# A change to a kernel

A Trainium2 kernel in raw Bass for eight cores. Each change is traced through the code before it is run; then its result is given, and at the end why.

## The inputs

From the reference program:

~~~python
kernel_name = 'mk_prb_d1_jaxref_1024_7d342d'
def setup_inputs(seed: int = 0):
    np.random.seed(seed)
    _w = jnp.asarray
    def _L0_attn_setup():
        import jax, jax.numpy as jnp
        import numpy as np
        _PAIRS = [(0, 1), (0, 2), (0, 3), (1, 2), (1, 3), (2, 3)]
        _J6 = jnp.array([[0, 0, 0, 0, 0, 1], [0, 0, 0, 0, -1, 0], [0, 0, 0, 1, 0, 0], [0, 0, 1, 0, 0, 0], [0, -1, 0, 0, 0, 0], [1, 0, 0, 0, 0, 0]], dtype=jnp.float32)
        _SCALE = 6.0 ** (-0.5)
        def exterior(p1, p2):
            parts = [p1[..., i] * p2[..., j] - p1[..., j] * p2[..., i] for i, j in _PAIRS]
            L = jnp.stack(parts, axis=-1)
            n = jnp.maximum(jnp.linalg.norm(L, axis=-1, keepdims=True), 1e-12)
            return L / n
        key = jax.random.key(seed)
        ks = jax.random.split(key, 9)
        B, T, D, H = (2, 2048, 1024, 16)
        s = D ** (-0.5)
        return {'x': jax.random.normal(ks[0], (B, T, D), dtype=jnp.float32), 'W1_q': jax.random.normal(ks[1], (4 * H, D), dtype=jnp.float32) * s, 'W2_q': jax.random.normal(ks[2], (4 * H, D), dtype=jnp.float32) * s, 'W1_k': jax.random.normal(ks[3], (4 * H, D), dtype=jnp.float32) * s, 'W2_k': jax.random.normal(ks[4], (4 * H, D), dtype=jnp.float32) * s, 'W_v': jax.random.normal(ks[5], (D, D), dtype=jnp.float32) * s, 'b_v': jnp.zeros((D,), dtype=jnp.float32), 'W_out': jax.random.normal(ks[6], (D, D), dtype=jnp.float32) * s, 'b_out': jnp.zeros((D,), dtype=jnp.float32)}
    _L0_attn_in = _L0_attn_setup()
    def _L0_ffn_setup():
        import jax, jax.numpy as jnp
        import numpy as np
        OUT_FEATURES = 512
        IN_FEATURES = 512
        def _unfold_tt(G1, G2):
            W = jnp.einsum('abcd,cefg->abefdg', G1, G2)
            return W.reshape(OUT_FEATURES, IN_FEATURES)
        key = jax.random.key(seed)
        ks = jax.random.split(key, 5)
        std = np.sqrt(2.0 / IN_FEATURES).astype(np.float32)
        x = jax.random.normal(ks[0], (8, 4096, 2 * IN_FEATURES), dtype=jnp.float32)
        G1_R = jax.random.uniform(ks[1], (1, 32, 4, 32), jnp.float32, -std, std)
        G2_R = jax.random.uniform(ks[2], (4, 16, 1, 16), jnp.float32, -std, std)
        G1_I = jax.random.uniform(ks[3], (1, 32, 4, 32), jnp.float32, -std, std)
        G2_I = jax.random.uniform(ks[4], (4, 16, 1, 16), jnp.float32, -std, std)
        bias_real = jnp.zeros((OUT_FEATURES,), jnp.float32)
        bias_imag = jnp.zeros((OUT_FEATURES,), jnp.float32)
        return {'x': x, 'G1_R': G1_R, 'G2_R': G2_R, 'G1_I': G1_I, 'G2_I': G2_I, 'bias_real': bias_real, 'bias_imag': bias_imag}
    _L0_ffn_in = _L0_ffn_setup()
    _d = {
        "L0_attn_x": _L0_attn_in["x"],
        "L0_attn_W1_q": _L0_attn_in["W1_q"],
        "L0_attn_W2_q": _L0_attn_in["W2_q"],
        "L0_attn_W1_k": _L0_attn_in["W1_k"],
        "L0_attn_W2_k": _L0_attn_in["W2_k"],
        "L0_attn_W_v": _L0_attn_in["W_v"],
        "L0_attn_b_v": _L0_attn_in["b_v"],
        "L0_attn_W_out": _L0_attn_in["W_out"],
        "L0_attn_b_out": _L0_attn_in["b_out"],
        "L0_ffn_G1_R": _L0_ffn_in["G1_R"],
        "L0_ffn_G2_R": _L0_ffn_in["G2_R"],
        "L0_ffn_G1_I": _L0_ffn_in["G1_I"],
        "L0_ffn_G2_I": _L0_ffn_in["G2_I"],
        "L0_ffn_bias_real": _L0_ffn_in["bias_real"],
        "L0_ffn_bias_imag": _L0_ffn_in["bias_imag"],
    }
    _x0 = _d["L0_attn_x"]
    _d["L0_attn_x"] = jax.random.normal(jax.random.fold_in(jax.random.key(seed), 1), (32, 2048, 1024), dtype=_x0.dtype)
    del _x0
    return _d
~~~

## The kernel

This version passes the check below. Lines that stand in the diff are not repeated here, as marked.

~~~python
import numpy as np
from collections import deque
from contextlib import ExitStack
import concourse.bass as bass
import concourse.mybir as mybir
from concourse.bass import AP
from concourse.bass_utils import run_bass_kernel_spmd
F32 = mybir.dt.float32
BF16 = mybir.dt.bfloat16
AF = mybir.ActivationFunctionType
OP = mybir.AluOpType
AX = mybir.AxisListType
NB = 4
T = 2048
D = 1024
H = 16
CH = 4
NCH = 4
RING = 20
SCALE = 6.0 ** (-0.5)
LN2 = 0.6931471805599453
COMP = [3, 2, 0, 1]
class Sem:
    def __init__(self, stack, nc, name):
        self.h = stack.enter_context(nc.semaphore(name))
        self.n = 0
        self.had = {}
    def inc(self, instr, k=1):
        instr.then_inc(self.h, k)
        self.n += k
        return self.n
    def wait(self, eng, n):
        if n > self.had.get(id(eng), 0):
            eng.wait_ge(self.h, n)
            self.had[id(eng)] = n
def view(t, off, dims, p0=0, np_=128):
    a = t[:]
    row = a.ap[0][0]
    return AP(a.tensor, a.offset + p0 * row + off, [[row, np_]] + [list(d) for d in dims])
def dview(a, off, dims):
    return AP(a.tensor, a.offset + off, [list(d) for d in dims])
def build(nb=NB):
    nc = bass.Bass("TRN2", target_bir_lowering=False, dynamic_dma_scratch_size=4096)
    def din(name, shape):
        return nc.dram_tensor(name, list(shape), F32, kind="ExternalInput").ap()
    x_d = din("x", [nb * T, D])
    wqk_d = din("wqkT", [D, 256])
    wv_d = din("wvT", [D, D])
    wo_d = din("woP", [D, D])
# ... lines 50 to 60 stand in the diff
        return st.enter_context(nc.sbuf_tensor(name, [128, cols], dtype))
    with st:
        wqk = sb("wqk", 8 * 256, BF16)
        wv = sb("wv", 8 * 1024, BF16)
        wo = sb("wo", 8 * 1024, BF16)
        wr = sb("wr", 4 * 512, BF16)
        wi = sb("wi", 4 * 512, BF16)
        wn = sb("wn", 4 * 512, BF16)
        xnT = [sb(f"xnT{i}", CH * 1024, BF16) for i in range(4)]
        vt = sb("vt", RING * 1024, BF16)
        fk = sb("fk", RING * 512, BF16)
        fq = [sb(f"fq{i}", 4 * 512, BF16) for i in range(2)]
        oT = [sb(f"oT{i}", 8 * 512, BF16) for i in range(2)]
        ex = [sb(f"ex{i}", 4 * 512, BF16) for i in range(3)]
        xst = [sb(f"xst{i}", D, F32) for i in range(3)]
        xb = [sb(f"xb{i}", D, F32) for i in range(2)]
        xnb = [sb(f"xnb{i}", D, BF16) for i in range(2)]
        fpad = sb("fpad", 2 * 1024, BF16)
        qks = sb("qks", 8 * 96, F32)
        ua = sb("ua", 4 * 96, F32)
        ub = sb("ub", 4 * 96, F32)
        n2 = sb("n2", 64, F32)
        rn = sb("rn", 64, F32)
# ... lines 84 to 94 stand in the diff
            return st.enter_context(nc.psum_tensor(name, [128, cols], F32))
        S = ps("S", 2048)
        OA = ps("OA", 512)
        OB = ps("OB", 512)
        DN = ps("DN", 512)
        F = ps("F", 512)
        def sem(name):
            return Sem(st, nc, "sem_" + name)
        tS, vS, sS, gS = sem("t"), sem("v"), sem("s"), sem("g")
        d_wqk, d_wv, d_wo, d_c = sem("wqk"), sem("wv"), sem("wo"), sem("c")
        d_tri, d_g2, d_b = sem("tri"), sem("g2"), sem("b")
        d_x = [sem(f"x{i}") for i in range(3)]
        d_xt = [sem(f"xt{i}") for i in range(2)]
        d_f = sem("f")
        d_xb = [sem(f"xb{i}") for i in range(2)]
        d_y = [sem(f"y{i}") for i in range(2)]
# ... lines 111 to 124 stand in the diff
        acc_free = [0, 0]
# ... lines 126 to 150 stand in the diff
                vS.wait(SY, x_used[s])
                d_x[s].inc(SY.dma_start(xst[s][:], x_d[t * 128:(t + 1) * 128, :]), 16)
        def ln_stats(t):
            s, q = t % 3, stat[t % 2]
            d_x[s].wait(VE, 16 * (t // 3 + 1))
# ... lines 156 to 212 stand in the diff
                return view(qks, v * 96 + slot * 16, [[192, 4], [16, 3], [1, 16]])
            def one3(v):
                return view(qks, v * 96, [[192, 4], [0, 3], [1, 16]])
            def first(t, half):
                return view(t, half * 48, [[96, 4], [1, 48]])
            def first3(t, half):
                return view(t, half * 48, [[96, 4], [16, 3], [1, 16]])
            def products():
                vS.wait(VE, f_tok)
                vS.inc(VE.tensor_tensor(first(ua, 0), plane(0, 2, 3), plane(1, 3, 3), OP.mult))
                vS.inc(VE.tensor_tensor(first(ub, 0), plane(0, 3, 3), plane(1, 2, 3), OP.mult))
                vS.inc(VE.tensor_tensor(first3(ua, 1), plane3(0, 1), one3(1), OP.mult))
                vS.inc(VE.tensor_tensor(first3(ub, 1), one3(0), plane3(1, 1), OP.mult))
            def squares():
                vS.wait(VE, vS.n)
                vS.inc(VE.tensor_tensor(ua[:], ua[:], ub[:], OP.subtract))
                vS.wait(VE, vS.n)
                vS.inc(VE.tensor_tensor(ub[:], ua[:], ua[:], OP.mult))
            got = []
            def norms():
                vS.wait(VE, vS.n)
                vS.inc(VE.tensor_reduce(view(n2, 0, [[16, 4], [1, 16]]),
# ... lines 235 to 248 stand in the diff
                    return view(ua, off, [[192, 2], [1, 16], [16, n]])
                def rnb(side, n):
                    return view(rn, side * 16, [[32, 2], [1, 16], [0, n]])
                vS.inc(VE.tensor_tensor(heads(0, 6), comps(0, 6), rnb(0, 6), OP.mult))
# ... lines 253 to 261 stand in the diff
                for j in range(2):
                    t = t0 + j
                    d_f.inc(SY.dma_start_transpose(
                        view(fq[c % 2], (t % CH) * 128, [[512, 4], [1, 128]]),
                        fpad[:, j * 1024:j * 1024 + 512]), 16)
# ... lines 267 to 281 stand in the diff
                                start=(kc == 0), stop=(kc == 7))
                if kc == 7:
                    tS.inc(ins)
                yield 1.0
            tS.wait(VE, tS.n)
# ... lines 287 to 295 stand in the diff
            if t < 2:
                vS.wait(SY, outb_in[0])
            d_xb[s].inc(SY.dma_start(xb[s][:], x_d[t * 128:(t + 1) * 128, :]), 16)
            d_xb[s].wait(GE, d_xb[s].n)
            vS.wait(GE, outb_in[0])
            for h in range(2):
# ... lines 302 to 311 stand in the diff
                          start=(kc == 0), stop=False)
                yield 1.0
            vS.wait(TE, o_in[c])
            d_wo.wait(TE, 64)
            for gs in range(8):
                o = gs * 512 + (t % CH) * 128
                ins = TE.matmul(F[:], oT[c % 2][:, o:o + 128],
                                wo[:, gs * 1024 + half * 512:gs * 1024 + half * 512 + 512],
                                start=False, stop=(gs == 7))
                if gs == 7:
                    tS.inc(ins)
                yield 1.0
            tS.wait(VE, tS.n)
# ... lines 325 to 379 stand in the diff
                                    start=(k == 0), stop=(k == 15))
                    if k == 15:
                        tS.inc(ins)
                    yield 1.0
                cols = slice(half * 512, half * 512 + 512)
                d_b.wait(VE, 32)
# ... lines 386 to 427 stand in the diff
                sS.wait(TE, acc_free[1])
            e = ex[i % 3]
            for part, acc in enumerate((OA, OB, DN)):
                for m in range(4):
                    o = (t % RING) * 1024 + (4 * g + m) * 64 + part * 32
                    ins = TE.matmul(acc[32 * m:32 * m + 32, off:512],
                                    ones[:, 0:32] if part == 2 else vt[:, o:o + 32],
# ... lines 435 to 571 stand in the diff
        for s in range(2):
            d_y[s].wait(SY, d_y[s].n)
    return nc
def kernel(L0_attn_x, L0_attn_W1_q, L0_attn_W2_q, L0_attn_W1_k, L0_attn_W2_k,
           L0_attn_W_v, L0_attn_b_v, L0_attn_W_out, L0_attn_b_out,
           L0_ffn_G1_R, L0_ffn_G2_R, L0_ffn_G1_I, L0_ffn_G2_I,
           L0_ffn_bias_real, L0_ffn_bias_imag):
    def f32(a):
        return np.asarray(a, dtype=np.float32)
    x = np.ascontiguousarray(f32(L0_attn_x))
    sides = [(f32(L0_attn_W1_q), f32(L0_attn_W2_q)), (f32(L0_attn_W1_k), f32(L0_attn_W2_k))]
    cols = [m.reshape(H, 4, D)[:, i, :] for side in sides for m in side for i in COMP]
    wqkT = np.ascontiguousarray(np.concatenate(cols, axis=0).T)
    wvT = np.ascontiguousarray(f32(L0_attn_W_v).T)
    feat = np.array([(4 * g + m) * 64 + s * 32 + d
                     for g in range(4) for s in range(2) for m in range(4) for d in range(32)])
    woP = np.ascontiguousarray(f32(L0_attn_W_out).T[feat])
# ... lines 589 to 603 stand in the diff
        m = dict(shared)
        m["x"] = np.ascontiguousarray(x[core * NB:(core + 1) * NB].reshape(NB * T, D))
        in_maps.append(m)
    res = run_bass_kernel_spmd(nc, in_maps, core_ids=list(range(8)))
    return np.concatenate([np.asarray(r["y"], dtype=np.float32).reshape(NB, T, D) for r in res.results], axis=0)
~~~

## The check

Each version is built for the chip and then run in the instruction-level simulator with its race detector on. The run must end, and the outputs must be finite and agree with the reference within bounds. A version can fail by a data race, a semaphore race, a deadlock, NaN or inf, wrong values, a read of memory that it has not written, or a refusal by the build. The simulator fills memory that was never written with NaN and refuses most reads of bytes that still belong to an earlier tile. The race detector takes semaphore waits and drains, with what follows from them, as order. Queue order serves between TensorE's matmuls and transposes, except in the row-tile case below; on another engine it does not order a compute instruction's write after an earlier compute instruction's read, whatever the distance. It also counts as data races, when nothing orders them, two engines on one PSUM bank and 32-partition quadrant, reads included; two matmuls from different row tiles of one tiling mode into one bank and quadrant; and two Pool instructions in which different Q7 cores both read or both write the same 16 partitions, the cores being counted from each operand's start partition. A wait on an engine's compute instruction covers its earlier compute instructions. Most reads of SBUF or PSUM bytes last written under another tensor's name are refused, padding included.

## Change 1, to the kernel above

~~~diff
--- before.py
+++ after.py
@@ -50,11 +50,9 @@
     bv_d = din("bvP", [128, 8])
     bout_d = din("bout", [D])
     bri_d = din("bri", [D])
-    g1_d = din("g1t", [2, 128, 32])
-    g2_d = din("g2c", [2, 4, 256])
-    del_d = din("c_delta", [128, 32])
-    tri_d = din("c_tri", [128, 128])
-    cv_d = din("c_vec", [128, 2])
+    g1_d = din("g1x", [2, 32, 128])
+    g2_d = din("g2x", [2, 16, 64])
+    tri_d = din("c_tri", [128, 256])
     y_d = nc.dram_tensor("y", [nb * T, D], F32, kind="ExternalOutput").ap()
     st = ExitStack()
     def sb(name, cols, dtype):
@@ -84,11 +82,9 @@
         stat = [sb(f"stat{i}", 16, F32) for i in range(2)]
         rden = sb("rden", 512, F32)
         outb = sb("outb", D, F32)
-        tri = sb("tri", 128, BF16)
+        tri = sb("tri", 256, BF16)
         ones = sb("ones", 32, BF16)
         cvec = sb("cvec", 2, F32)
-        delta = sb("delta", 32, F32)
-        g1s = sb("g1s", 64, F32)
         bvs = sb("bvs", 8, F32)
         bvh = sb("bvh", 16, BF16)
         def ps(name, cols):
@@ -111,14 +107,17 @@
         TE, VE, SE, GE, SY = nc.tensor, nc.vector, nc.scalar, nc.gpsimd, nc.sync
         NT = nb * T // 128
         NC = NT // CH
-        f_free = [("v", 0)]
+        f_free = [0]
         x_used = [0, 0, 0]
         xt_in = {}
+        xnb_free = [None, None]
         xt_used = {}
         f_in = {}
+        fpad_free = [None]
         v_in = {}
         o_in = {}
         o_used = {}
+        q_used = [0, 0]
         kv_used = {}
         s_free = [0, 0]
         ex_free = [0, 0, 0]
@@ -126,25 +125,28 @@
         xb_in = [0, 0]
         outb_in = [0]
         ffn_in = [0]
-        for i in range(3):
-            d_x[i].inc(SY.dma_start(xst[i][:], x_d[i * 128:(i + 1) * 128, :]), 16)
-        d_c.inc(SY.dma_start(cvec[:], cv_d), 16)
-        d_c.inc(SY.dma_start(delta[:], del_d), 16)
-        d_c.inc(SY.dma_start(bvs[:], bv_d), 16)
-        for ri in range(2):
-            d_c.inc(SY.dma_start(g1s[:, ri * 32:(ri + 1) * 32], g1_d[ri]), 16)
-        g2s = [xb[0][:, 0:256], xb[0][:, 256:512]]
+        def wait_for(eng, token):
+            if token is not None:
+                token[0].wait(eng, token[1])
+        ident = tri[:, 128:256]
+        d_tri.inc(GE.dma_start(tri[:], tri_d), 16)
         d_wqk.inc(GE.dma_start(view(wqk, 0, [[256, 8], [1, 256]]),
                                dview(wqk_d, 0, [[256, 128], [128 * 256, 8], [1, 256]])), 16)
-        d_tri.inc(GE.dma_start(tri[:], tri_d), 16)
-        for q in range(4):
-            d_wv.inc(GE.dma_start(view(wv, q * 2048, [[1024, 2], [1, 1024]]),
-                                  dview(wv_d, q * 256 * 1024, [[1024, 128], [128 * 1024, 2], [1, 1024]])), 16)
+        for half in range(2):
+            for q in range(2):
+                d_wv.inc(GE.dma_start(view(wv, q * 4096 + half * 512, [[1024, 4], [1, 512]]),
+                                      dview(wv_d, q * 512 * 1024 + half * 512,
+                                            [[1024, 128], [128 * 1024, 4], [1, 512]])), 16)
         for q in range(4):
             d_wo.inc(GE.dma_start(view(wo, q * 2048, [[1024, 2], [1, 1024]]),
                                   dview(wo_d, q * 256 * 1024, [[1024, 128], [128 * 1024, 2], [1, 1024]])), 16)
+        for i in range(3):
+            d_x[i].inc(SY.dma_start(xst[i][:], x_d[i * 128:(i + 1) * 128, :]), 16)
+        vS.inc(VE.memset(cvec[:, 0:1], 1e-5))
+        vS.inc(VE.memset(cvec[:, 1:2], 20 * LN2))
         vS.inc(VE.memset(ones[:], 1.0))
         vS.inc(VE.memset(fpad[:], 0.0))
+        consts = vS.n
         def load_x(t):
             s = t % 3
             if t >= 3:
@@ -156,57 +158,90 @@
             vS.inc(VE.bn_stats(q[:, 0:6], xst[s][:, 0:512]))
             vS.inc(VE.bn_stats(q[:, 6:12], xst[s][:, 512:1024]))
             vS.wait(VE, vS.n)
-            vS.inc(VE.bn_aggr(q[:, 12:14], q[:, 0:12]))
-            vS.wait(SE, vS.n)
-            d_c.wait(SE, 80)
+            return vS.inc(VE.bn_aggr(q[:, 12:14], q[:, 0:12]))
+        def ln_rstd(t, stats):
+            q = stat[t % 2]
+            vS.wait(SE, max(stats, consts))
             sS.inc(SE.activation(q[:, 14:15], q[:, 13:14], AF.Ln, bias=cvec[:, 0:1]))
             sS.wait(SE, sS.n)
-            sS.inc(SE.activation(q[:, 15:16], q[:, 14:15], AF.Exp, scale=-0.5))
-            return sS.n
-        def ln_apply(t, rstd):
+            return sS.inc(SE.activation(q[:, 15:16], q[:, 14:15], AF.Exp, scale=-0.5))
+        def ln_apply(t, rstd, on_pe=False):
             s, q, u = t % 3, stat[t % 2], t % 2
             c = t // CH
             sS.wait(VE, rstd)
-            if t >= 2:
-                d_xt[u].wait(VE, 16 * (t // 2))
+            wait_for(VE, xnb_free[u])
             x_used[s] = vS.inc(VE.tensor_scalar(xnb[u][:], xst[s][:], q[:, 12:13], q[:, 15:16],
                                                 OP.subtract, OP.mult))
+            if on_pe:
+                transpose_x(t)
+                return
             vS.wait(SY, x_used[s])
             if c >= 4:
                 tS.wait(SY, xt_used[c - 4])
             dst = view(xnT[c % 4], (t % CH) * 1024, [[128, 8], [1, 128]])
-            xt_in[t] = (u, d_xt[u].inc(SY.dma_start_transpose(dst, xnb[u][:]), 16))
-        def ln_pieces(t):
+            xt_in[t] = xnb_free[u] = (d_xt[u], d_xt[u].inc(SY.dma_start_transpose(dst, xnb[u][:]), 16))
+        def ln_pieces(t, then):
             got = []
-            return [lambda: got.append(ln_stats(t)), lambda: ln_apply(t, got[0])]
-        def wait_f():
-            eng, n = f_free[0]
-            (vS if eng == "v" else sS).wait(TE, n)
+            def apply():
+                ln_apply(t, got[1])
+                then()
+            return [("v", lambda: got.append(ln_stats(t))),
+                    ("s", lambda: got.append(ln_rstd(t, got[0]))),
+                    ("v", apply)]
+        def transpose_pe(p, blocks):
+            sS.wait(TE, s_free[p])
+            d_tri.wait(TE, 16)
+            for k, blk in enumerate(blocks):
+                ins = TE.matmul(S[:, p * 1024 + k * 128:p * 1024 + (k + 1) * 128], blk, ident,
+                                start=True, stop=True)
+            return tS.inc(ins)
+        def transpose_x(t):
+            p, u = t % 2, t % 2
+            vS.wait(TE, x_used[t % 3])
+            mm = transpose_pe(p, [xnb[u][:, k * 128:(k + 1) * 128] for k in range(8)])
+            xnb_free[u] = (tS, mm)
+            tS.wait(SE, mm)
+            o = (t % CH) * 1024
+            s_free[p] = sS.inc(SE.activation(xnT[t // CH][:, o:o + 1024], S[:, p * 1024:(p + 1) * 1024],
+                                             AF.Copy))
+            xt_in[t] = (sS, sS.n)
+        def transpose_features(t0):
+            for j in range(2):
+                t, p = t0 + j, j
+                mm = transpose_pe(p, [fpad[:, j * 1024 + k * 128:j * 1024 + (k + 1) * 128] for k in range(8)])
+                tS.wait(SE, mm)
+                sS.inc(SE.activation(view(fq[0], t * 128, [[512, 4], [1, 128]]),
+                                     view(S, p * 1024, [[128, 4], [1, 128]]), AF.Copy))
+                s_free[p] = sS.inc(SE.activation(fk[:, t * 512:t * 512 + 512],
+                                                 S[:, p * 1024 + 512:(p + 1) * 1024], AF.Copy))
+            fpad_free[0] = (tS, mm)
+            f_in[t0 // 2] = (sS, sS.n)
         def xnT_of(t, kc):
             o = (t % CH) * 1024 + kc * 128
             return xnT[(t // CH) % 4][:, o:o + 128]
-        def qk_unit(c, p, bg):
+        def evicted(n):
+            f_free[0] = n
+            background()
+        def qk_unit(c, p, on_pe=False):
             t0 = c * CH + 2 * p
             d_wqk.wait(TE, 16)
-            wait_f()
+            vS.wait(TE, f_free[0])
             for j in range(2):
-                u, n = xt_in[t0 + j]
-                d_xt[u].wait(TE, n)
+                wait_for(TE, xt_in[t0 + j])
                 for kc in range(8):
                     ins = TE.matmul(F[:, j * 256:(j + 1) * 256], xnT_of(t0 + j, kc),
                                     wqk[:, kc * 256:(kc + 1) * 256], start=(kc == 0), stop=(kc == 7))
                     if (j, kc) == (1, 7):
                         tS.inc(ins)
                     yield 0.5
-            mm = tS.n
-            while bg:
-                bg.popleft()()
-            tS.wait(VE, mm)
+            while ext:
+                ext.popleft()[1]()
+            tS.wait(VE, tS.n)
             vS.inc(VE.tensor_copy(view(qks, 0, [[96, 8], [1, 64]]), view(F, 0, [[64, 8], [1, 64]])))
-            f_free[0] = ("v", vS.inc(VE.tensor_copy(view(qks, 64, [[96, 8], [1, 32]]),
-                                                    view(F, 16, [[64, 8], [1, 32]]))))
-            bg.extend(exterior_pieces(t0))
-        def exterior_pieces(t0):
+            n = vS.inc(VE.tensor_copy(view(qks, 64, [[96, 8], [1, 32]]), view(F, 16, [[64, 8], [1, 32]])))
+            ext.extend(exterior_pieces(t0, on_pe))
+            evicted(n)
+        def exterior_pieces(t0, on_pe=False):
             def plane(v, slot, n):
                 return view(qks, v * 96 + slot * 16, [[192, 4], [1, n * 16]])
             def plane3(v, slot):
@@ -235,14 +270,15 @@
                                         view(ub, 0, [[96, 4], [1, 16], [16, 6]]), AX.X, OP.add))
                 vS.wait(VE, vS.n)
                 vS.inc(VE.tensor_scalar(n2[:], n2[:], 1e-24, None, OP.max))
-                vS.wait(SE, vS.n)
-                d_c.wait(SE, 80)
+                got.append(vS.n)
+            def rsqrt():
+                vS.wait(SE, max(got[0], consts))
                 sS.inc(SE.activation(rn[:], n2[:], AF.Ln, scale=2.0 ** 40))
                 sS.wait(SE, sS.n)
                 got.append(sS.inc(SE.activation(rn[:], rn[:], AF.Exp, scale=-0.5, bias=cvec[:, 1:2])))
             def scale():
-                sS.wait(VE, got[0])
-                d_f.wait(VE, d_f.n)
+                sS.wait(VE, got[1])
+                wait_for(VE, fpad_free[0])
                 def heads(off, n):
                     return (view(fpad, off, [[1024, 2], [32, 16], [1, n]]))
                 def comps(off, n):
@@ -253,9 +289,12 @@
                 vS.inc(VE.tensor_tensor(heads(512, 3), comps(96 + 48, 3), rnb(1, 3), OP.mult))
                 vS.inc(VE.tensor_tensor(heads(515, 3), comps(96, 3), rnb(1, 3), OP.mult))
                 c = t0 // CH
+                if on_pe:
+                    vS.wait(TE, vS.n)
+                    transpose_features(t0)
+                    return
                 vS.wait(SY, vS.n)
-                if c >= 2:
-                    tS.wait(SY, o_used_before_q[c % 2])
+                tS.wait(SY, q_used[c % 2])
                 b = t0 // 16
                 if b >= 1:
                     tS.wait(SY, kv_used[b - 1] if t0 % 16 >= CH else kv_used.get(b - 2, 0))
@@ -267,15 +306,13 @@
                     d_f.inc(SY.dma_start_transpose(
                         view(fk, (t % RING) * 512, [[128, 4], [1, 128]]),
                         fpad[:, j * 1024 + 512:j * 1024 + 1024]), 16)
-                f_in[t0 // 2] = d_f.n
+                f_in[t0 // 2] = fpad_free[0] = (d_f, d_f.n)
             f_tok = vS.n
-            return [products, squares, norms, scale]
-        o_used_before_q = [0, 0]
+            return [("v", products), ("v", squares), ("v", norms), ("s", rsqrt), ("v", scale)]
         def v_unit(t, half):
-            u, n = xt_in[t]
-            d_xt[u].wait(TE, n)
-            d_wv.wait(TE, 64)
-            wait_f()
+            wait_for(TE, xt_in[t])
+            d_wv.wait(TE, 32 * half + 32)
+            vS.wait(TE, f_free[0])
             for kc in range(8):
                 ins = TE.matmul(F[:], xnT_of(t, kc),
                                 wv[:, kc * 1024 + half * 512:kc * 1024 + half * 512 + 512],
@@ -287,9 +324,11 @@
             b = t // 16
             if b >= 1:
                 tS.wait(VE, kv_used[b - 1] if t % 16 >= CH else kv_used.get(b - 2, 0))
+            if t == 2 * CH:
+                gS.wait(VE, ffn_in[0])
             o = (t % RING) * 1024 + half * 512
             v_in[t, half] = vS.inc(VE.tensor_copy(vt[:, o:o + 512], F[:]))
-            f_free[0] = ("v", v_in[t, half])
+            evicted(v_in[t, half])
         def load_xb(t):
             s = t % 2
             d_y[s].wait(SY, 16 * (t // 2))
@@ -302,10 +341,10 @@
                 gS.inc(GE.tensor_tensor(xb[s][:, h * 512:(h + 1) * 512], xb[s][:, h * 512:(h + 1) * 512],
                                         outb[:, h * 512:(h + 1) * 512], OP.add))
             xb_in[s] = gS.n
-        def out_unit(t, half, later):
+        def out_unit(t, half):
             c, s = t // CH, t % 2
-            vS.wait(TE, ffn_in[0])
-            wait_f()
+            gS.wait(TE, ffn_in[0])
+            vS.wait(TE, f_free[0])
             for kc in range(8):
                 w = (wr, wi)[half] if kc < 4 else (wn, wr)[half]
                 TE.matmul(F[:], xnT_of(t, kc), w[:, (kc % 4) * 512:(kc % 4) * 512 + 512],
@@ -325,55 +364,54 @@
             xt_used[c] = o_used[c] = tS.n
             gS.wait(VE, xb_in[s])
             cols = slice(half * 512, half * 512 + 512)
-            f_free[0] = ("v", vS.inc(VE.tensor_tensor(xb[s][:, cols], F[:], xb[s][:, cols], OP.add)))
+            n = vS.inc(VE.tensor_tensor(xb[s][:, cols], F[:], xb[s][:, cols], OP.add))
             if half == 1:
                 vS.wait(SY, vS.n)
                 d_y[s].inc(SY.dma_start(y_d[t * 128:(t + 1) * 128, :], xb[s][:]), 16)
                 if t + 2 < NT:
                     later.append(lambda: load_xb(t + 2))
-        def ffn_unit(ri, j):
-            eb = oT[1][:].bitcast(F32)
-            d_c.wait(VE, 80)
-            d_g2.wait(VE, 32)
-            tS.wait(VE, ffn_mm[0])
-            for h in range(2):
-                vS.inc(VE.tensor_tensor(
-                    dview(eb, h * 1024, [eb.ap[0], [128, 8], [16, 8], [1, 16]]),
-                    view(delta, j * 8, [[0, 8], [1, 8], [0, 16]]),
-                    view(xb[0], ri * 256 + h * 128, [[16, 8], [0, 8], [1, 16]]), OP.mult))
-            vS.wait(TE, vS.n)
-            wait_f()
-            for e in range(16):
-                ins = TE.matmul(F[:, e * 32:(e + 1) * 32], eb[:, e * 128:(e + 1) * 128],
-                                g1s[:, ri * 32:(ri + 1) * 32], start=True, stop=True)
-                if e == 15:
-                    ffn_mm[0] = tS.inc(ins)
-                yield 0.5
-            tS.wait(VE, tS.n)
-            src = view(F, 0, [[1, 32], [32, 16]])
-            dst = (wr, wi)[ri]
-            vS.inc(VE.tensor_copy(view(dst, j * 512, [[16, 32], [1, 16]]), src))
-            if ri == 1:
-                vS.inc(VE.tensor_scalar(view(wn, j * 512, [[16, 32], [1, 16]]), src, -1.0, None, OP.mult))
-            f_free[0] = ("v", vS.n)
-            ffn_in[0] = vS.n
-        ffn_mm = [0]
+            evicted(n)
+        def ffn_weights():
+            fb = vt[:].bitcast(F32)
+            g1o, g2o, to = 8 * 512, 8 * 512 + 1024, 8 * 512 + 1536
+            def fview(off, dims):
+                return dview(fb, off, [list(fb.ap[0])] + dims)
+            for ri in range(2):
+                for j in range(4):
+                    d_g2.inc(SY.dma_start(fview(g1o + (ri * 4 + j) * 128, [[1, 128]]),
+                                          dview(g1_d[ri], j * 8 * 128, [[128, 8], [0, 16], [1, 128]])), 16)
+                d_g2.inc(SY.dma_start(fview(g2o + ri * 64, [[1, 64]]),
+                                      dview(g2_d[ri], 0, [[0, 8], [64, 16], [1, 64]])), 16)
+            d_g2.wait(GE, d_g2.n)
+            for ri in range(2):
+                for j in range(4):
+                    for c in range(4):
+                        a = fview(g1o + (ri * 4 + j) * 128 + c * 32, [[1, 32], [0, 16]])
+                        b = fview(g2o + ri * 64 + c * 16, [[0, 32], [1, 16]])
+                        if c > 0:
+                            gS.inc(GE.tensor_tensor(fview(to + 512, [[16, 32], [1, 16]]), a, b, OP.mult))
+                            gS.wait(GE, gS.n)
+                            dst = fview(to, [[1, 512]]) if c < 3 else (wr, wi)[ri][:, j * 512:(j + 1) * 512]
+                            gS.inc(GE.tensor_tensor(dst, fview(to, [[1, 512]]), fview(to + 512, [[1, 512]]),
+                                                    OP.add))
+                        else:
+                            gS.inc(GE.tensor_tensor(fview(to, [[16, 32], [1, 16]]), a, b, OP.mult))
+                        gS.wait(GE, gS.n)
+            ffn_in[0] = gS.inc(GE.tensor_scalar(wn[:], wi[:], -1.0, None, OP.mult))
         def bias_unit():
-            d_c.wait(VE, 80)
+            d_c.wait(VE, 16)
             vS.inc(VE.tensor_copy(bvh[:, 0:8], bvs[:]))
             vS.wait(VE, vS.n)
             vS.inc(VE.tensor_tensor(bvh[:, 8:16], bvs[:], bvh[:, 0:8], OP.subtract))
             vS.wait(VE, vS.n)
             vS.inc(VE.tensor_copy(view(vt, 18 * 1024, [[128, 16], [1, 128]]), view(bvh, 0, [[1, 16], [0, 128]])))
             tok = vS.n
-            vS.wait(GE, ffn_in[0])
-            tS.wait(GE, ffn_mm[0])
             for s, src in enumerate((bout_d, bri_d)):
                 d_b.inc(GE.dma_start(xb[s][:], dview(src, 0, [[0, 128], [1, 1024]])), 16)
             d_wo.wait(TE, 64)
             vS.wait(TE, tok)
             for half in range(2):
-                wait_f()
+                vS.wait(TE, f_free[0])
                 for k in range(16):
                     ins = TE.matmul(F[:], vt[:, 18 * 1024 + k * 128:18 * 1024 + k * 128 + 128],
                                     wo[:, (k % 8) * 1024 + half * 512:(k % 8) * 1024 + half * 512 + 512],
@@ -386,42 +424,50 @@
                 vS.inc(VE.tensor_tensor(outb[:, cols], xb[0][:, cols], xb[1][:, cols], OP.add))
                 tS.wait(VE, tS.n)
                 vS.wait(VE, vS.n)
-                f_free[0] = ("v", vS.inc(VE.tensor_tensor(outb[:, cols], F[:], outb[:, cols], OP.add)))
+                evicted(vS.inc(VE.tensor_tensor(outb[:, cols], F[:], outb[:, cols], OP.add)))
             outb_in[0] = vS.n
             load_xb(0)
             load_xb(1)
-        def scores(i, c, g, kt, pair):
+        def shape(c, kt):
+            return max(kt - 4 * (c % NCH), 0) * 128
+        def scores(c, g, kt):
             b, w = c // NCH, c % NCH
             t = 16 * b + kt
-            off = max(kt - 4 * w, 0) * 128
-            sS.wait(TE, s_free[pair])
-            d_f.wait(TE, f_in[max(t // 2, (16 * b + 4 * w + 3) // 2)])
-            for j in range(2):
-                m = 2 * pair + j
+            off = shape(c, kt)
+            sS.wait(TE, max(s_free))
+            wait_for(TE, f_in[max(t // 2, (16 * b + 4 * w + 3) // 2)])
+            for m in range(4):
+                o = (t % RING) * 512 + g * 128
                 ins = TE.matmul(S[:, m * 512 + off:(m + 1) * 512],
-                                fk[32 * m:32 * m + 6, (t % RING) * 512 + g * 128:(t % RING) * 512 + g * 128 + 128],
+                                fk[32 * m:32 * m + 6, o:o + 128],
                                 fq[c % 2][32 * m:32 * m + 6, g * 512 + off:(g + 1) * 512],
                                 start=True, stop=True, tile_position=(32 * m, 0))
-            o_used_before_q[c % 2] = tS.inc(ins)
-            tS.wait(SE, tS.n)
+                if m % 2 == 1:
+                    tS.inc(ins)
+            q_used[c % 2] = tS.n
+        def exps(i, c, kt, mm, part):
+            off = shape(c, kt)
+            m, n = (2 * part, 2) if part is not None else (0, 4)
+            tS.wait(SE, mm)
             tS.wait(SE, ex_free[i % 3])
-            e = ex[i % 3]
-            dims = [[512, 2], [1, 512 - off]]
-            s_free[pair] = sS.inc(SE.activation(view(e, pair * 1024 + off, dims),
-                                                view(S, pair * 1024 + off, dims), AF.Exp, scale=SCALE))
-            tok = ("s", sS.n)
-            if pair == 1 and kt >= 4 * w:
-                sS.wait(VE, sS.n)
-                d_tri.wait(VE, 16)
-                blk = view(e, off, [[512, 4], [1, 128]])
-                tok = ("v", vS.inc(VE.tensor_tensor(blk, blk, view(tri, 0, [[0, 4], [1, 128]]), OP.mult)))
-            return tok
+            dims = [[512, n], [1, 512 - off]]
+            k = sS.inc(SE.activation(view(ex[i % 3], m * 512 + off, dims),
+                                     view(S, m * 512 + off, dims), AF.Exp, scale=SCALE))
+            if part in (0, None):
+                s_free[0] = k
+            if part in (1, None):
+                s_free[1] = k
+        def mask(i, c, g, kt, tok):
+            sS.wait(VE, tok[1])
+            d_tri.wait(VE, 16)
+            blk = view(ex[i % 3], shape(c, kt), [[512, 4], [1, 128]])
+            return (vS, vS.inc(VE.tensor_tensor(blk, blk, view(tri, 0, [[0, 4], [1, 128]]), OP.mult)))
         def sums(i, c, g, kt, tok):
             b, w = c // NCH, c % NCH
             t = 16 * b + kt
             last = 4 * w + 3
-            off = max(kt - 4 * w, 0) * 128
-            (sS if tok[0] == "s" else vS).wait(TE, tok[1])
+            off = shape(c, kt)
+            wait_for(TE, tok)
             vS.wait(TE, v_in[t, g // 2])
             if kt == 0:
                 vS.wait(TE, acc_free[0])
@@ -435,137 +481,146 @@
                                     e[:, m * 512 + off:(m + 1) * 512],
                                     start=(kt == 0), stop=(kt == last), tile_position=(0, 32 * m))
             ex_free[i % 3] = tS.inc(ins)
-            if kt == last:
-                normalize(c, g)
-        def normalize(c, g):
+            if kt == last and g == 3 and w == NCH - 1:
+                kv_used[b] = tS.n
+        def reciprocals():
             tS.wait(SE, tS.n)
             vS.wait(SE, acc_free[0])
             acc_free[1] = sS.inc(SE.activation(rden[:], DN[:], AF.Ln))
             sS.wait(SE, sS.n)
-            sS.inc(SE.activation(rden[:], rden[:], AF.Exp, scale=-1.0))
-            sS.wait(VE, sS.n)
+            return sS.inc(SE.activation(rden[:], rden[:], AF.Exp, scale=-1.0))
+        def normalize(c, g, mm, r):
+            tS.wait(VE, mm)
+            sS.wait(VE, r)
             tS.wait(VE, o_used.get(c - 2, 0))
-            if c == 1:
-                tS.wait(VE, ffn_mm[0])
             for part, acc in enumerate((OA, OB)):
                 o = (2 * g + part) * 512
                 vS.inc(VE.tensor_tensor(oT[c % 2][:, o:o + 512], acc[:], rden[:], OP.mult))
             acc_free[0] = vS.n
             if g == 3:
                 o_in[c] = vS.n
-                if c % NCH == NCH - 1:
-                    kv_used[c // NCH] = tS.n
-        for ri in range(2):
-            d_g2.inc(SY.dma_start(xb[0][:, ri * 256:(ri + 1) * 256],
-                                  dview(g2_d[ri], 0, [[256, 4], [0, 32], [1, 256]])), 16)
-        d_tri.wait(TE, 16)
-        vS.wait(TE, 2)
-        bg = deque()
+        ext = deque()
+        lns = deque()
         later = deque()
-        for t in range(CH):
-            for piece in ln_pieces(t):
+        def background():
+            lanes = [lane for lane in (ext, lns) if lane]
+            for lane in lanes:
+                kind, piece = lane.popleft()
                 piece()
-            load_x(t + 3)
+                if kind == "v":
+                    return
+        vS.wait(TE, consts)
+        d_c.inc(SY.dma_start(bvs[:], bv_d), 16)
+        def ln_group(tiles):
+            ready = {}
+            for k, t in enumerate(tiles):
+                ready[t] = ln_rstd(t, ln_stats(t))
+                if k > 0:
+                    ln_apply(tiles[k - 1], ready[tiles[k - 1]], True)
+                    load_x(tiles[k - 1] + 3)
+            ln_apply(tiles[-1], ready[tiles[-1]], True)
+            load_x(tiles[-1] + 3)
+        ln_group(range(CH))
         for p in range(2):
-            for _ in qk_unit(0, p, bg):
+            for _ in qk_unit(0, p, True):
                 pass
-            while bg:
-                bg.popleft()()
-        for t in range(CH):
-            for half in range(2):
+            while ext:
+                ext.popleft()[1]()
+        ffn_weights()
+        ln_group(range(CH, 2 * CH))
+        for half in range(2):
+            for t in range(CH):
                 for _ in v_unit(t, half):
                     pass
-            for piece in ln_pieces(CH + t):
-                piece()
-            if CH + t + 3 < NT:
-                load_x(CH + t + 3)
-        pend = None
+        def chunk_units(c):
+            nxt, prev = c + 1, c - 1
+            qk = [qk_unit(nxt, p) for p in range(2)] if nxt < NC else []
+            vs = [v_unit(nxt * CH + t, h) for t in range(CH) for h in range(2)] if nxt < NC else []
+            if c == 0:
+                outs = [bias_unit()]
+            else:
+                outs = [out_unit(prev * CH + t, h) for t in range(CH) for h in range(2)]
+            cost = 8.0 * len(qk) + 8.0 * len(vs) + (32.0 if c == 0 else 16.0 * len(outs))
+            units = deque()
+            if qk:
+                units.extend([qk[0], vs[0], vs[1]])
+            rest = deque(vs[2:])
+            for k, o in enumerate(outs):
+                units.append(o)
+                if rest:
+                    units.append(rest.popleft())
+                if k == 1 or len(outs) == 1:
+                    units.extend(qk[1:])
+            units.extend(rest)
+            return units, cost
+        pend = deque()
+        ends = deque()
         i = 0
+        BOUND = 14.0
+        def pull(units, state, target):
+            while units and state[0] < target:
+                try:
+                    state[0] += next(units[0])
+                except StopIteration:
+                    units.popleft()
+                    return
+        def finish_sums(p):
+            sums(*p)
+            _, c, g, kt, _ = p
+            if kt == 4 * (c % NCH) + 3:
+                mm = tS.n
+                ends.append((c, g, mm, reciprocals()))
         for c in range(NC):
             w = c % NCH
-            units = deque()
-            cost = 0.0
-            proj = deque()
-            outs = deque()
-            if c + 1 < NC:
-                for p in range(2):
-                    units.append(qk_unit(c + 1, p, bg))
-                cost += 16
-                for t in range(CH):
-                    for half in range(2):
-                        proj.append(v_unit((c + 1) * CH + t, half))
-                cost += 64
-            if c == 0:
-                for ri in range(2):
-                    for j in range(4):
-                        outs.append(ffn_unit(ri, j))
-                outs.append(bias_unit())
-                cost += 64 + 32
-            else:
-                for t in range(CH):
-                    for half in range(2):
-                        outs.append(out_unit((c - 1) * CH + t, half, later))
-                cost += 128
-            while proj or outs:
-                if proj:
-                    units.append(proj.popleft())
-                if outs:
-                    units.append(outs.popleft())
-            ln = deque()
+            units, cost = chunk_units(c)
             if c + 2 < NC:
-                for t in range(CH):
-                    tt = (c + 2) * CH + t
-                    a, z = ln_pieces(tt)
-                    ln.append(a)
-                    def apply(z=z, tt=tt):
-                        z()
-                        if tt + 3 < NT:
-                            later.append(lambda: load_x(tt + 3))
-                    ln.append(apply)
-            steps = [(g, kt) for g in range(4) for kt in range(4 * w + 4)]
-            state = {"done": 0.0, "n": 0}
-            def pull(target, one_unit=True):
-                while units and state["done"] < target:
-                    try:
-                        state["done"] += next(units[0])
-                    except StopIteration:
-                        units.popleft()
-                        if one_unit:
-                            return
-            total_bg = 8 + len(ln)
-            popped = 0
+                for t in range((c + 2) * CH, (c + 3) * CH):
+                    lns.extend(ln_pieces(t, lambda t=t: later.append(lambda: load_x(t + 3)) if t + 3 < NT else None))
+            nk = 4 * w + 4
+            steps = [(g, kt) for g in range(4) for kt in range(nk)]
+            per = (cost - 4 * BOUND) / (len(steps) - 4)
+            state, target = [0.0], 0.0
             for k, (g, kt) in enumerate(steps):
-                left = len(steps) - k
-                per = cost / len(steps)
-                bonus = 6.0 if (kt == 0 and g > 0) or kt == 0 else 0.0
-                tok = scores(i, c, g, kt, 0)
-                pull(per * (k + 0.5) + bonus)
-                tok = scores(i, c, g, kt, 1)
-                if pend is not None:
-                    sums(*pend)
-                pend = (i, c, g, kt, tok)
-                pull(per * (k + 1) + bonus)
-                while popped < total_bg * (k + 1) / len(steps):
-                    if bg:
-                        bg.popleft()()
-                    elif ln:
-                        ln.popleft()()
-                    popped += 1
+                quota = BOUND if kt == 1 else per
+                scores(c, g, kt)
+                mm = tS.n
+                whole = shape(c, kt) >= 256
+                exps(i, c, kt, mm if whole else mm - 1, None if whole else 0)
+                if pend and pend[-1][3] >= 4 * (pend[-1][1] % NCH):
+                    p = pend.pop()
+                    pend.append(p[:4] + (mask(*p),))
+                if quota > 9.0 and k >= 2:
+                    pull(units, state, target + 0.4 * quota)
+                if len(pend) == 2:
+                    finish_sums(pend.popleft())
+                if not whole:
+                    exps(i, c, kt, mm, 1)
+                pend.append((i, c, g, kt, (sS, sS.n)))
+                target += quota
+                if ends and c < NC - 1:
+                    pull(units, state, target - 0.3 * quota)
+                while ends:
+                    normalize(*ends.popleft())
+                pull(units, state, target)
                 if later and k % 2 == 1:
                     later.popleft()()
                 i += 1
             while units:
-                pull(1e9, False)
-            while bg:
-                bg.popleft()()
-            while ln:
-                ln.popleft()()
+                pull(units, state, 1e9)
+            for lane in (ext, lns):
+                while lane:
+                    lane.popleft()[1]()
             while later:
                 later.popleft()()
-        sums(*pend)
+        p = pend.pop()
+        pend.append(p[:4] + (mask(*p),))
+        while pend:
+            finish_sums(pend.popleft())
+        while ends:
+            normalize(*ends.popleft())
         for t in range(CH):
             for half in range(2):
-                for _ in out_unit((NC - 1) * CH + t, half, later):
+                for _ in out_unit((NC - 1) * CH + t, half):
                     pass
             while later:
                 later.popleft()()
@@ -589,15 +644,13 @@
     bvP = np.ascontiguousarray(f32(L0_attn_b_v)[feat].reshape(8, 128).T)
     bout = np.ascontiguousarray(f32(L0_attn_b_out))
     bri = np.concatenate([f32(L0_ffn_bias_real), f32(L0_ffn_bias_imag)])
-    g1t = np.stack([np.ascontiguousarray(f32(a)[0].transpose(1, 2, 0).reshape(128, 32))
+    g1x = np.stack([np.ascontiguousarray(f32(a)[0].transpose(2, 1, 0).reshape(32, 128))
                     for a in (L0_ffn_G1_R, L0_ffn_G1_I)])
-    g2c = np.stack([np.ascontiguousarray(f32(a)[:, :, 0, :].reshape(4, 256))
+    g2x = np.stack([np.ascontiguousarray(f32(a)[:, :, 0, :].transpose(2, 0, 1).reshape(16, 64))
                     for a in (L0_ffn_G2_R, L0_ffn_G2_I)])
-    c_delta = np.tile(np.eye(32, dtype=np.float32), (4, 1))
-    c_tri = (np.arange(128)[None, :] >= np.arange(128)[:, None]).astype(np.float32)
-    c_vec = np.tile(np.array([1e-5, 20 * LN2], dtype=np.float32), (128, 1))
-    shared = dict(wqkT=wqkT, wvT=wvT, woP=woP, bvP=bvP, bout=bout, bri=bri, g1t=g1t, g2c=g2c,
-                  c_delta=c_delta, c_tri=c_tri, c_vec=c_vec)
+    c_tri = np.concatenate([(np.arange(128)[None, :] >= np.arange(128)[:, None]).astype(np.float32),
+                            np.eye(128, dtype=np.float32)], axis=1)
+    shared = dict(wqkT=wqkT, wvT=wvT, woP=woP, bvP=bvP, bout=bout, bri=bri, g1x=g1x, g2x=g2x, c_tri=c_tri)
     nc = build(NB)
     in_maps = []
     for core in range(8):
~~~

### Trace

1. Diff, in order.
 - Inputs: g1x, g2x and a 256-wide c_tri holding mask and identity; c_vec and c_delta go. `tri` has 256 columns; `delta` and `g1s` go.
 - State: `f_free` is a plain vS count; `xnb_free`, `fpad_free` and `q_used` are new.
 - Loads: wv is now two halves, two DMAs each, on d_wv; cvec comes from memsets.
 - LN and features: split into pieces; the first 8 x tiles and the chunk 0 features are transposed by TensorE through S.
 - qk, v and out units: `evicted` runs background pieces. v_unit waits `d_wv.wait(TE, 32 * half + 32)`.
 - FFN weights are built on Pool in a float32 view of vt.
 - Attention: exps split by pair, two pending sums, delayed normalize, new scheduling.

2. FFN values. W[b*16+e, d*16+g] needs G1[b,c,d]·G2[c,e,g] summed over c. g1x row d holds c*32+b, and g2x row g holds c*16+e. Partition p of block j receives d = 8j+p//16 from `[[128, 8], [0, 16], [1, 128]]`, and g = p%16 from `[[0, 8], [64, 16], [1, 64]]`. The output column is 16b+e. The values agree.

3. FFN storage. Float32 offsets 4096 to 6655 of vt are bf16 columns 8192 to 13311, slots 8 to 12. Prologue and chunk 0 v_units write slots 0 to 7, and the bias unit writes 18 and 19. The first clash is t=8, closed by `if t == 2 * CH: gS.wait(VE, ffn_in[0])`. The ten d_g2 DMAs are waited at their total, 160. Each Pool operation is followed by `gS.wait(GE, gS.n)`, or, for the final write of wn, by TensorE's `gS.wait(TE, ffn_in[0])`.

4. TensorE transposes. Do eight `start=True` matmuls into two banks harm each other? They write disjoint 128-column blocks and none accumulates. The Trainium skill's PSUM page says that the first flag clears bits and not data, so earlier blocks stay. TE waits `s_free[p]`, d_tri at 16 and x_used. ScalarE waits mm before its copy. xnb is protected by `(tS, mm)`, and fpad by the second tile's mm, which also covers the first. fpad padding was set by the memset, below `consts`, which TE waits for. fk and fq destinations for t=0..3 are fresh.

5. Weight load, half 0. The trips are
`for half in range(2):` / `for q in range(2):` / `d_wv.inc(GE.dma_start(...), 16)`.
 - (half 0, q 0): kc 0..3, columns 0..511, count 16.
 - (0, 1): kc 4..7, count 32.
 - (1, 0) and (1, 1): columns 512..1023, counts 48 and 64.
No wait lies between the four on Pool's queue, so all can be in flight. The first v_unit, t=0 half 0, executes `d_wv.wait(TE, 32)` and reads kc 0..7 of the first half.
Can 32 be reached by other increments? The Trainium skill's page on DMA: Bandwidth & Descriptors says a SWDGE DMA posts 16 separate increments from 16 engines that finish independently, and that two in-flight DMAs sharing a semaphore can satisfy a wait before the earlier one has landed. For example, 16 from the first, 10 from the second and 6 from the third reach 32 while part of kc 4..7 is absent.

6. Could another wait order those DMAs? d_tri and d_wqk use their own semaphores and neither counts wv. Pool's next waits, for d_g2, come after all four wv issues and cover only SY DMAs. The first `d_wo.wait(TE, 64)` is in bias_unit, after the prologue v_units, and counts other transfers. Sharing Pool's queue does not help, since the same page says DMAs through one queue are not ordered in completion. The removed code waited for 64, the total of all four, so it had no such ambiguity. For half 1 the threshold is 64, the full total. The threshold of 32 has no closing line.

7. Other semaphores. Transposes on d_f come in fours; the next four are issued only after VE waited `fpad_free[0]`, the previous total. For d_xt[u] the next DMA waits on xnb_free[u] through VE. d_c has one DMA and its wait is 16. These stay unambiguous.

8. Attention ring. At step i, finish_sums handles i-2, and ex[i%3] was freed by sums of i-3, issued at step i-1. Part 0 reads banks 0 and 1 after tS reaches mm-1, whose increment sits at m=1; part 1 reads banks 2 and 3 after mm. Scores wait for the maximum of both s_free entries. The mask runs once per pending entry, before its sums. DN is released by acc_free[1], OA and OB by acc_free[0].

9. Chunk boundaries. In c=4, k=0 completes only qk[0], since pull returns at StopIteration. k=1 finishes c=3's last sums and sets kv_used[0] before v_unit(20). In c=15, k=0 gives the out unit two steps, and normalize at k=1 sets o_in[14] before its ninth. Both lookups exist.

10. Could the end flush deadlock on `load_x`? In c=0, with 12 evictions, apply(8) falls in vs[5] at k=13, and load_x(11) is popped in that same odd step. The flush then emits stats(11) with its load already issued. In c=4, o1 ends near k=4 and its load_xb is popped at k=5, before out_unit(t+2) ends near k=10. No cycle appears.

11. Ranking. The address, value and scheduling checks close. The shared count of d_wv in step 5 stays open and exists on every schedule, as early as the prologue. It should be reported as a wait that different increments can meet; the possible stale read of wv is its consequence. The remaining doubt is whether the detector regards same-queue Pool DMAs as ordered.

Verdict before the run: it fails with a semaphore race (chance of passing: 13 in 100).

### Result

The version failed with a semaphore race.

~~~text
SemaphoreRace: PE (I-520) waits for semaphore $105 sem_wv >= 32, which can be met by Pool (I-45) (incremented it to 16), Pool (I-46) (incremented it to 32) and also by Pool (I-47) (incremented it to 48), Pool (I-48) (incremented it to 64): on hardware the wait may pass after either.
~~~

## Trying a fix

Steps 5 and 6 found it: PE I-520 is v_unit's wait for 32 on sem_wv, and Pool I-45 to I-48 are the four loads. I-47 and I-48 belong to half 1. Each half needs its own semaphore, waited at its total, 32; that keeps the early start.

~~~diff
--- before.py
+++ after.py
@@ -98,5 +98,6 @@
             return Sem(st, nc, "sem_" + name)
         tS, vS, sS, gS = sem("t"), sem("v"), sem("s"), sem("g")
-        d_wqk, d_wv, d_wo, d_c = sem("wqk"), sem("wv"), sem("wo"), sem("c")
+        d_wqk, d_wo, d_c = sem("wqk"), sem("wo"), sem("c")
+        d_wv = [sem(f"wv{i}") for i in range(2)]
         d_tri, d_g2, d_b = sem("tri"), sem("g2"), sem("b")
         d_x = [sem(f"x{i}") for i in range(3)]
@@ -135,5 +136,5 @@
         for half in range(2):
             for q in range(2):
-                d_wv.inc(GE.dma_start(view(wv, q * 4096 + half * 512, [[1024, 4], [1, 512]]),
+                d_wv[half].inc(GE.dma_start(view(wv, q * 4096 + half * 512, [[1024, 4], [1, 512]]),
                                       dview(wv_d, q * 512 * 1024 + half * 512,
                                             [[1024, 128], [128 * 1024, 4], [1, 512]])), 16)
@@ -312,5 +313,5 @@
         def v_unit(t, half):
             wait_for(TE, xt_in[t])
-            d_wv.wait(TE, 32 * half + 32)
+            d_wv[half].wait(TE, 32)
             vS.wait(TE, f_free[0])
             for kc in range(8):
~~~

Each semaphore now receives exactly two DMAs, 32 in all, so a wait for 32 can pass only when both transfers of that half have landed. The other DMA waits printed count full totals or are chained slot by slot. One more semaphore is taken. The remaining risk is a second fault in the new attention schedule or the Pool weight build that this report hid. Chance of passing: 83 in 100.

The patched version passed the check.

The run confirms that the race on `sem_wv` is gone and that no second fault lay behind it in this check; the patched version was not run on a chip. The patch cures the fault: a count of 32 on either semaphore now needs both of that half's loads to land. Half 0 still starts without waiting for half 1. It gives up only one further semaphore, and the printed lines show no other place to mend.

## Why change 1 failed

The deciding rule is in the Trainium skill's "DMA: Bandwidth & Descriptors": a SWDGE DMA's 16 increments come from engines that finish independently, so a partial count on a semaphore shared by DMAs that are in flight together names no particular transfer. Before the change the wait asked for 64, the sum of all four loads, which no partial set can reach.

A chip could be harmed too: TensorE may read part of `wv` before it lands. The page records stale reads on trn2 from this pattern; this kernel on a chip is not run.

The trace in hindsight. Step 5 decided it, and its sum 16 + 10 + 6 = 32 recounts correctly. Step 6 rightly found no other wait that orders the four DMAs. The message settles the doubt left in step 11: the detector does not take Pool's queue order as ordering the completions of these DMAs. The pass of the patched version, which keeps the FFN storage, TensorE transposes and attention schedule, agrees with steps 2 to 4 and 7 to 10 as far as the check goes, but for one sentence of step 8. The mask does not run for every pending entry: by `if pend and pend[-1][3] >= 4 * (pend[-1][1] % NCH):` it runs once for each entry whose `kt` is at least `4 * w`, and the other entries go to `sums` unmasked.

To carry over. When a change makes a wait count only part of the increments that a semaphore receives, check that every increment that it does not count is ordered after the wait or after the increments that it counts; issue order on one queue does not make a partial count name particular transfers.
